# A change to a kernel

A Trainium2 kernel in raw Bass. Each change is traced through the code before it is run; then its result is given, and at the end why.

## The inputs

From the reference program:

~~~python
kernel_name = 'mk_adaln_d2_jaxref_r8_0b04e9'
~~~

The reference program's inputs, by name, type and shape:

~~~text
L0_attn_u: float32 [1, 1024, 256]
L0_attn_W_in: float32 [256, 1156]
L0_attn_conv_w: float32 [640, 4]
L0_attn_conv_b: float32 [640]
L0_attn_dt_bias: float32 [4]
L0_attn_A_log: float32 [4]
L0_attn_D: float32 [4]
L0_attn_norm_w: float32 [512]
L0_attn_W_out: float32 [512, 256]
L0_ffn_Wg: float32 [256, 8]
L0_ffn_W1: float32 [8, 256, 352]
L0_ffn_W3: float32 [8, 256, 352]
L0_ffn_W2: float32 [8, 352, 256]
L0_ffn_sw1: float32 [256, 352]
L0_ffn_sw3: float32 [256, 352]
L0_ffn_sw2: float32 [352, 256]
L0_c: float32 [1, 256]
L0_wmod: float32 [256, 1536]
L1_attn_w_qkv: float32 [5120, 256]
L1_attn_w_o: float32 [256, 2048]
L1_attn_q_norm_w: float32 [128]
L1_attn_q_norm_b: float32 [128]
L1_attn_k_norm_w: float32 [128]
L1_attn_k_norm_b: float32 [128]
L1_ffn_w_gate: float32 [256, 1024]
L1_ffn_w_up: float32 [256, 1024]
L1_ffn_w_down: float32 [1024, 256]
L1_c: float32 [1, 256]
L1_wmod: float32 [256, 1536]
~~~

## The kernel

This version passes the check below. Parts that the changes do not touch are left out, as marked.

~~~python
from contextlib import ExitStack
import concourse.bass as bass
import numpy as np
from concourse import mybir
ALU = mybir.AluOpType
ACT = mybir.ActivationFunctionType
F32 = mybir.dt.float32
BF16 = mybir.dt.bfloat16
F16 = mybir.dt.float16
U32 = mybir.dt.uint32
AX_X = mybir.AxisListType.X
P = 128
T = 1024
NT = T // P
D = 256
KD = D // P
DI = 512
NH = 4
NS = 64
E = 8
CAP = T // E
H = 352
KH = 3
HP = KH * P
HQ, HKV, DH = 16, 4, 128
REP = HQ // HKV
FF = 1024
MASKED = -1e30
NEVER = 4096.0
class PsumPlan:
    def __init__(self):
        self.turn = {}
        self.used = {}
    def add(self, job, slot):
        assert job not in self.turn, job
        self.turn[job] = (slot, self.used.get(slot, 0))
        self.used[slot] = self.used.get(slot, 0) + 1
MOE_HT_AT = {0: 5, 1: 7}
def layer0_jobs():
    jobs = [("modcol",), ("modrow", 0), ("modrow", 1)]
# ... lines 41 to 66 left out
BESIDE = {
# ... lines 68 to 84 left out
def layer1_steps():
    first = [("sh1", 1, 0), ("sh3", 1, 0), ("sh1", 1, 1), ("sh3", 1, 1), ("combine", 0), ("ln3", 0),
             ("sh1", 1, 2), ("sh3", 1, 2), ("combine", 1), ("h3T", 0), ("combine", 2), ("combine", 3),
             ("proj", 0, "k"), ("proj", 0, 0), ("proj", 0, "v"), ("eT", 0), ("shout", 4), ("rope", 0, "k"),
             ("shout", 5), ("proj", 0, 1), ("rope", 0, 0), ("qkT", 0, "k"), ("shout", 6), ("split", 0, "k"), ("proj", 0, 2),
             ("rope", 0, 1), ("qkT", 0, 0), ("shout", 7), ("proj", 0, 3), ("split", 0, 0), ("rope", 0, 2), ("qkT", 0, 1),
             ("gate", 0, 0), ("split", 0, 1), ("rope", 0, 3), ("combine", 4), ("qkT", 0, 2), ("split", 0, 2),
             ("combine", 5), ("qkT", 0, 3), ("split", 0, 3), ("combine", 6), ("combine", 7)]
    last = [("oT", 3), ("wo",), ("ln4",), ("h4T",), ("gu", 0), ("gu", 1), ("gu", 2), ("gu", 3),
            ("sparse",), ("hsT", 0), ("hsT", 1), ("down",)]
    steps = [(None, [work]) for work in first]
    for i in range(NT):
        for h in range(HQ):
            steps.append(((i, h), [(kind, i + di, *rest) for kind, di, *rest in BESIDE[h]
                                   if 0 <= i + di < NT]))
    return steps + [(None, [(kind, NT - 1, *rest)]) for kind, *rest in last]
AHEAD = 2
def after(att):
    i, h = att
    n = i * HQ + h + AHEAD
    return (n // HQ, n % HQ) if n < NT * HQ else None
def groups(i):
    return [range(j, min(j + 4, i + 1)) for j in range(0, i + 1, 4)]
W_SCALE = 2.0 ** 10
Q_SCALE, K_SCALE = 2.0 ** 7, 2.0 ** 4
S_UNSCALE = 1.0 / (Q_SCALE * K_SCALE)
PAIRS = ((0, 0), (1, 0), (0, 1))
W_ORDER = (8, 0, 9, 1, 2, 3, 4, 5, 6, 7)
W_PARTS = 2 * len(W_ORDER)
PSUM_OF = {"proj": "M", "gate": "M", "wo": "M", "gu": "M", "down": "M",
           "sh1": "M", "sh3": "M", "shout": "M",
           "h3T": "T", "h4T": "T", "eT": "T", "qkT": "T", "oT": "T", "hsT": "T"}
def layer1_jobs(steps):
    jobs = []
    turns = big = 0
    for att, beside in steps:
        if att == (0, 0):
            jobs += [(("S", 0, h), f"S{h % 2}") for h in range(AHEAD)]
        if att:
            for g in range(len(groups(att[0]))):
                jobs.append((("PT", *att, g), f"T{turns % 2}"))
                turns += 1
        if att and after(att):
            i, h = after(att)
            jobs.append((("S", i, h), f"S{h % 2}"))
        for work in beside:
            if work[0] in PSUM_OF:
                slot = PSUM_OF[work[0]]
                if slot == "T":
                    slot = f"T{turns % 2}"
                    turns += 1
                elif att is None:
                    slot = ("M", "O", "S0", "S1")[big % 4]
                    big += 1
                jobs.append((work, slot))
        if att:
            jobs.append((("O", *att), "O"))
    return jobs
def build(nc, consts_d, tables_d, vectors_d, x_d, W_in_d, W_out_d, Wg_d, W1_d, W3_d, W2_d, sw1_d,
          sw3_d, sw2_d, wmod0_d, wmod1_d, wqkv_d, wo_d, wgate_d, wup_d, wdown_d, out_d):
    xd_d = nc.dram_tensor("expert_rows", [E * CAP, D], F32, kind="Internal").ap()
    oe_d = nc.dram_tensor("expert_outputs", [E * CAP, D], F32, kind="Internal").ap()
    ctx = ExitStack()
    with ctx:
        def sb(name, words, dt=F32, parts=P):
            return ctx.enter_context(nc.sbuf_tensor(name, [parts, words], dt))
        def sem(name):
            return ctx.enter_context(nc.semaphore(name))
        consts = sb("consts", 512)
        ident, tri, stril = (consts[:, k * P:(k + 1) * P] for k in range(3))
        rank_weight, expert_base = consts[:, 384:448], consts[:, 448:512]
        rope_cos_sin = sb("rope_cos_sin", 2 * NT * 64)
        rope_cs = rope_cos_sin[:, :].rearrange("p (a i d) -> p a i d", a=2, i=NT)
        x = sb("x", NT * D)[:, :].rearrange("p (i d) -> p i d", i=NT)
        vectors = sb("vectors", 560)
# ... lines 160 to 186 left out
        class Region:
            def __init__(self, at, end):
                self.at, self.end = at, end
            def take(self, n):
                a = arena[:, self.at:self.at + n]
                self.at += n
                assert self.at <= self.end, (self.at, self.end)
                return a
        TAIL = 2 * E * KD * HP + 3 * KH * D
# ... lines 196 to 212 left out
        BT = xT[:, 4, :]
        CT = r.take(T)
# ... lines 215 to 217 left out
        Xdt, xD, M1, MT, Xs, S = (two(DI).rearrange("p b (h d) -> p b h d", h=NH) for _ in range(6))
# ... lines 219 to 259 left out
        oT = r.take(HQ * P).rearrange("p (h t) -> p h t", h=HQ)
        PT = two(512)
        gate = two(512)
# ... lines 263 to 268 left out
        r = Region(0, moe_acts)
        raws = [oT[:, 4 * n:4 * n + 4, :] for n in range(4)]
        ropeds = [pr[:, n // 2, n % 2 * 512:(n % 2 + 1) * 512].rearrange("p (h d) -> p h d", h=4) for n in range(4)]
        raw_of = lambda r_no: raws[r_no] if r_no < 4 else raw
# ... lines 273 to 276 left out
        t_i = r.take(512).rearrange("p (s h d) -> p s h d", s=2, h=4)
        assert r.at == NT * D
        rope_E = r.take(256).rearrange("p (qk d) -> p qk d", qk=2)
        eT = r.take(256).rearrange("p (qk t) -> p qk t", qk=2)
# ... lines 281 to 284 left out
        q_tt = two(4)
        nmax, rsum, rinv = r.take(4), r.take(4), r.take(4)
        r = Region(NT * D + KD * 512, moe_acts)
        osb = r.take(512)
        xn1.append(r.take(D))
        h3T.append(r.take(D))
        h3T = [t.bitcast(F16).rearrange("p (v k t) -> p v k t", v=2, k=KD) for t in h3T]
        h3_full = consts[:, 256:512].rearrange("p (k t) -> p k t", k=KD)
        sum_of = lambda r_no: raws[r_no] if r_no < 4 else roped
        nmax_scaled = small[:, 42:46]
        def qk_of(work):
            _, i, c = work
            if c == "k":
                return lambda v: kT[:, v, :, i * P:(i + 1) * P]
            return lambda v: qT[:, v, 4 * c:4 * c + 4, :]
        psum = ctx.enter_context(nc.psum_tensor("psum", [P, 8, 512], F32))
        steps = layer1_steps()
        plan = PsumPlan()
        for n, job in enumerate(layer0_jobs()):
            plan.add(job, n % 8)
        for job, slot in layer1_jobs(steps):
            plan.add(job, slot)
        BANK_OF = {"S0": 0, "S1": 2, "T0": 4, "T1": 5, "O": 6, "M": 7}
        filled = {s: sem(f"filled_{s}") for s in plan.used}
        drained = {s: sem(f"drained_{s}") for s in plan.used}
        def bank(job):
            slot = plan.turn[job][0]
            b = BANK_OF.get(slot, slot)
            if job[0] == "S":
                return psum[:, b:b + 2, :].rearrange("p b n -> p (b n)")
            return psum[:, b, :]
        def landed(eng, job):
            slot, n = plan.turn[job]
            eng.wait_ge(filled[slot], n + 1)
        def taken(eng, job):
            slot, n = plan.turn[job]
            eng.wait_ge(drained[slot], n + 1)
        def is_drained(job):
            return drained[plan.turn[job][0]]
        def is_filled(job):
            return filled[plan.turn[job][0]]
        ln_order = [("mix", i) for i in range(NT)] + [("moe", i) for i in range(NT)]
        for _, beside in steps:
            ln_order += [(w[0], w[1]) for w in beside if w[0] in ("ln3", "ln4")]
        ln_no = {key: n for n, key in enumerate(ln_order)}
        sparse_no = lambda i: i + 1
        rope_no = {}
        for i in range(NT):
            for c in ("k", 0, 1, 2, 3):
                rope_no[i, c] = len(rope_no)
        pt_no = {}
        for i in range(NT):
            for h in range(HQ):
                for g in range(len(groups(i))):
                    pt_no[i, h, g] = len(pt_no)
        pt_key = {n: key for key, n in pt_no.items()}
        names = ["consts", "tables", "vectors", "x", "W_in", "W_out", "Wg", "W1", "W3", "W2",
                 "sw", "wmod", "wo", "wffn", "xd_rows"]
# ... lines 343 to 374 left out
        gate_tanh, gate_ready = sem("gate_tanh"), sem("gate_ready")
# ... lines 376 to 379 left out
        def _(sp):
            sp.dma_start(consts[:, :], consts_d).then_inc(loaded["consts"], 16)
            sp.dma_start(vectors[:, :], vectors_d).then_inc(loaded["vectors"], 16)
            for l, w in enumerate((wmod0_d, wmod1_d)):
                sp.dma_start(wmod[:, l], w.rearrange("(k p) n -> p k n", p=P)).then_inc(loaded["wmod"], 16)
            sp.dma_start(x, x_d[0].rearrange("(i p) d -> p i d", p=P)).then_inc(loaded["x"], 16)
            sp.dma_start(W_in, W_in_d.rearrange("(k p) n -> p k n", p=P)).then_inc(loaded["W_in"], 16)
            sp.dma_start(W_out, W_out_d.rearrange("(k p) n -> p k n", p=P)).then_inc(loaded["W_out"], 16)
            sp.dma_start(Wg, Wg_d.rearrange("(k p) n -> p k n", p=P)).then_inc(loaded["Wg"], 16)
            sp.wait_ge(pool_init, 1)
            for w, w_d in ((sw1, sw1_d), (sw3, sw3_d)):
                sp.dma_start(w[:, :, 0:H], w_d.rearrange("(k p) h -> p k h", p=P)).then_inc(loaded["sw"], 16)
            sp.dma_start(sw2[:, 0:2, :], sw2_d[0:2 * P].rearrange("(k p) n -> p k n", p=P)).then_inc(loaded["sw"], 16)
            sp.dma_start(sw2[0:H - 2 * P, 2, :], sw2_d[2 * P:H]).then_inc(loaded["sw"], 16)
            sp.wait_ge(dve_init, 1)
            sp.dma_start(xd_d.rearrange("(e s) d -> s e d", e=E),
                         zeros.unsqueeze(1).to_broadcast([P, E, D])).then_inc(zeroed, 16)
            for e in range(E):
                sp.dma_start(W1[:, e, :, 0:H], W1_d[e].rearrange("(k p) h -> p k h", p=P)).then_inc(loaded["W1"], 16)
                sp.dma_start(W3[:, e, :, 0:H], W3_d[e].rearrange("(k p) h -> p k h", p=P)).then_inc(loaded["W3"], 16)
            sp.dma_start(rope_cos_sin[:, :], tables_d).then_inc(loaded["tables"], 16)
            sp.wait_ge(x_mixed, NT)
            sp.wait_ge(moe_free, 2)
            sp.wait_ge(pool_init, 2)
            for e in range(E):
                sp.dma_start(W2[:, e, 0:2, :], W2_d[e, 0:2 * P].rearrange("(k p) n -> p k n", p=P)).then_inc(loaded["W2"], 16)
                sp.dma_start(W2[0:H - 2 * P, e, 2, :], W2_d[e, 2 * P:H]).then_inc(loaded["W2"], 16)
            def load_w(n):
                if n >= 4:
                    sp.wait_ge(w_split, n - 3)
                cols = slice(W_ORDER[n // 2] * 512, (W_ORDER[n // 2] + 1) * 512)
                sp.dma_start(staged[n % 4], wqkv_d[n % 2 * P:(n % 2 + 1) * P, cols]).then_inc(w_full[n % 4], 16)
            for n in range(4):
                load_w(n)
            sp.wait_ge(scattered, 16 * NT)
            sp.dma_start(xd, xd_d.rearrange("(e s) d -> s e d", e=E)).then_inc(loaded["xd_rows"], 16)
            for n in range(4, W_PARTS):
                load_w(n)
            for i in range(NT):
                sp.wait_ge(gathered[i], 16)
            landed(sp, ("eout", E - 1))
            sp.dma_start(wo, wo_d.rearrange("(h p) n -> p h n", p=P)).then_inc(loaded["wo"], 16)
            sp.dma_start(wgate, wgate_d.rearrange("(k p) n -> p k n", p=P)).then_inc(loaded["wffn"], 16)
            sp.dma_start(wup, wup_d.rearrange("(k p) n -> p k n", p=P)).then_inc(loaded["wffn"], 16)
            sp.dma_start(wdown, wdown_d.rearrange("(k p) n -> p k n", p=P)).then_inc(loaded["wffn"], 16)
            for i in range(NT):
                sp.wait_ge(x_out, i + 1)
                sp.dma_start(out_d[0, i * P:(i + 1) * P, :], x[:, i, :]).then_inc(stored, 16)
            sp.wait_ge(stored, 16 * NT)
        @block.tensor
        def _(pe):
            order = iter(plan.turn)
            def claim(job):
                assert next(order) == job, job
                slot, n = plan.turn[job]
                if n:
                    pe.wait_ge(drained[slot], n)
                return bank(job)
            def mm(out, lhsT, rhs, start=True, stop=True):
                return nc.tensor.matmul(out, lhsT=lhsT, rhs=rhs, start=start, stop=stop)
            pe.wait_ge(sc_ready, 1)
# ... lines 441 to 456 left out
            def transpose_h(which, g):
                pe.wait_ge(ln_done, ln_no[which, 2 * g + 1] + 1)
                ps = claim(("hT", which, g))
                for k in range(KD):
                    for t in range(2):
                        last = nc.tensor.transpose(ps[:, k * D + t * P:k * D + (t + 1) * P],
                                                   xn[:, 2 * g + t, k * P:(k + 1) * P], ident)
                last.then_inc(is_filled(("hT", which, g)), 1)
# ... lines 465 to 487 left out
            def front(c):
# ... lines 489 to 498 left out
                mm(ps[:, 256:260], tri, a_dt(c))
                mm(ps[:, 260:264], ones[:, :], a_dt(c)).then_inc(is_filled(("misc", c)), 1)
                ps = claim(("seg", c))
                pe.wait_ge(m1_ready, c + 1)
# ... lines 503 to 505 left out
            def turn_yg(c):
                ps = claim(("ygT", c))
                pe.wait_ge(yg_ready, c + 1)
                for m in range(4):
                    last = nc.tensor.transpose(ps[:, m * P:(m + 1) * P], yg[:, c % 2, m, :], ident)
                last.then_inc(is_filled(("ygT", c)), 1)
            def mix_out(c):
                ps = claim(("mixout", c))
                taken(pe, ("ygT", c))
                for k in range(4):
                    last = mm(ps[:, 0:D], ygT[:, k, :], W_out[:, k, :], k == 0, k == 3)
                last.then_inc(is_filled(("mixout", c)), 1)
            pe.wait_ge(loaded["W_out"], 16)
            front(0)
            for c in range(NT):
# ... lines 521 to 524 left out
                else:
                    pe.wait_ge(pool_init, 1)
                mm(ps, CT[0:NS, cols], S[0:NS, c % 2].rearrange("p h d -> p (h d)")).then_inc(is_filled(("yoff", c)), 1)
                ps = claim(("ydiag", c))
                pe.wait_ge(mt_ready, c + 1)
# ... lines 530 to 535 left out
                pe.wait_ge(misc_act, c + 1)
                mm(ps[0:NS, :], B_tok[:, c % 2, :], Xs[:, c % 2].rearrange("p h d -> p (h d)")).then_inc(is_filled(("state", c)), 1)
                if c:
                    turn_yg(c - 1)
# ... lines 540 to 560 left out
            def shared_up(name, n, m):
                w = {"sh1": sw1, "sh3": sw3}[name]
                ps = claim((name, n, m))
                for k in range(KD):
                    last = mm(ps, w[:, k, m * P:(m + 1) * P], hT[:, n, k, :], k == 0, k == KD - 1)
                last.then_inc(is_filled((name, n, m)), 1)
            def shared_down(i):
                taken(pe, ("sh3", i // 4, KH - 1))
                ps = claim(("shout", i))
                for m in range(KH):
                    last = mm(ps[:, 0:D], hs[i // 4][:, m, i % 4 * P:(i % 4 + 1) * P], sw2[:, m, :], m == 0, m == KH - 1)
                last.then_inc(is_filled(("shout", i)), 1)
            pe.wait_ge(loaded["sw"], 64)
            for m in range(KH):
                shared_up("sh1", 0, m)
                shared_up("sh3", 0, m)
                if m == 0:
                    ps = claim(("rank",))
                    pe.wait_ge(oh_ready, 1)
                    mm(ps[:, 0:64], tri, route[:, 2, :], True, False)
                    mm(ps[:, 0:64], ones[:, :], route[:, 3, :], False, True).then_inc(is_filled(("rank",)), 1)
            for i in range(4):
                shared_down(i)
# ... lines 584 to 591 left out
            def expert_up(e):
                pe.wait_ge(loaded["W1"], 16 * E)
                pe.wait_ge(loaded["W3"], 16 * E)
                taken(pe, ("xdT", e // 2))
                for name, w in (("e1", W1), ("e3", W3)):
                    ps = claim((name, e))
                    for m in range(KH):
                        for k in range(KD):
                            last = mm(ps[:, m * P:(m + 1) * P], w[:, e, k, m * P:(m + 1) * P],
                                      xdT[:, k, e, :], k == 0, k == KD - 1)
                    last.then_inc(is_filled((name, e)), 1)
# ... lines 603 to 614 left out
            def scores(i, h):
                ps = claim(("S", i, h))
                g = h // REP
                pe.wait_ge(qk_split, rope_no[i, g] + 1)
                n = (i + 1) * P
                for at in range(0, n, 512):
                    end = min(at + 512, n)
                    for a, b in PAIRS:
                        mm(ps[:, at:end], qT[:, a, h, :], kT[:, b, g, at:end], (a, b) == PAIRS[0],
                           end < n and (a, b) == PAIRS[-1])
                mm(ps[:, i * P:n], ident_h[:, :], mask_h[:, :], False, True).then_inc(is_filled(("S", i, h)), 1)
            def project(job, chunk):
                i = job[1]
                pe.wait_ge(h3_split, i + 1)
                if i == 0:
                    pe.wait_ge(w_split, 2 * W_ORDER.index(chunk) + 2)
                ps = claim(job)
                for k in range(KD):
                    for a, b in PAIRS:
                        last = mm(ps, h3T[i % 2][:, a, k, :], wqkv[:, chunk, b, k, :], k == 0 and (a, b) == PAIRS[0],
                                  k == KD - 1 and (a, b) == PAIRS[-1])
                last.then_inc(is_filled(job), 1)
            def beside_pe(work):
# ... lines 638 to 648 left out
                elif kind == "h4T":
# ... lines 650 to 653 left out
                    last.then_inc(is_filled(work), 1)
                elif kind == "proj":
                    project(work, {"k": 8, "v": 9}.get(rest[0], rest[0]))
                elif kind == "gate":
                    project(work, 4 + rest[0])
                elif kind == "eT":
                    pe.wait_ge(tab_ready, i + 1)
                    ps = claim(work)
                    for a in range(2):
                        last = nc.tensor.transpose(ps[:, a * P:(a + 1) * P], rope_E[:, a, :], ident)
                    last.then_inc(is_filled(work), 1)
                elif kind == "qkT":
                    r_no = rope_no[i, rest[0]]
                    pe.wait_ge(rope_r, r_no + 1)
                    pe.wait_ge(rope_i, r_no + 1)
                    ps = claim(work)
                    for a in range(4):
                        last = nc.tensor.transpose(ps[:, a * P:(a + 1) * P], roped_of(r_no)[:, a, :], ident)
                    last.then_inc(is_filled(work), 1)
                elif kind == "oT":
                    g = rest[0]
                    taken(pe, ("O", i, 4 * g + 3))
                    ps = claim(work)
                    for a in range(4):
                        last = nc.tensor.transpose(ps[:, a * P:(a + 1) * P], osb[:, a * P:(a + 1) * P], ident)
                    last.then_inc(is_filled(work), 1)
                elif kind == "wo":
                    if i == 0:
                        pe.wait_ge(loaded["wo"], 16)
                    for g in range(4):
                        taken(pe, ("oT", i, g))
                    ps = claim(work)
                    for h in range(HQ):
                        last = mm(ps[:, 0:D], oT[:, h, :], wo[:, h, :], h == 0, h == HQ - 1)
                    last.then_inc(is_filled(work), 1)
                elif kind == "gu":
                    c = rest[0]
                    if i == 0 and c == 0:
                        pe.wait_ge(loaded["wffn"], 48)
                    taken(pe, ("h4T", i))
                    w = (wgate, wup)[c % 2]
                    ps = claim(work)
                    for k in range(KD):
                        last = mm(ps, h4T[:, k, :], w[:, k, c // 2 * 512:(c // 2 + 1) * 512], k == 0, k == KD - 1)
                    last.then_inc(is_filled(work), 1)
                elif kind == "hsT":
                    g = rest[0]
                    pe.wait_ge(sparse_ready, sparse_no(i))
                    ps = claim(work)
                    for a in range(4):
                        b = 4 * g + a
                        last = nc.tensor.transpose(ps[:, a * P:(a + 1) * P], sg[:, b * P:(b + 1) * P], ident)
                    last.then_inc(is_filled(work), 1)
                elif kind == "down":
                    for g in range(2):
                        taken(pe, ("hsT", i, g))
                    ps = claim(work)
                    for m in range(FF // P):
                        last = mm(ps[:, 0:D], hsT[:, m, :], wdown[:, m, :], m == 0, m == FF // P - 1)
                    last.then_inc(is_filled(work), 1)
            for att, beside in steps:
                if att == (0, 0):
                    for h in range(AHEAD):
                        scores(0, h)
                if att:
                    i, h = att
                    taken(pe, ("S", i, h))
                    for g, js in enumerate(groups(i)):
                        ps = claim(("PT", i, h, g))
                        for a, j in enumerate(js):
                            last = nc.tensor.transpose(ps[:, a * P:(a + 1) * P], pr[:, h % 2, j * P:(j + 1) * P], ident)
                        last.then_inc(is_filled(("PT", i, h, g)), 1)
                if att and after(att):
                    scores(*after(att))
                for work in beside:
                    beside_pe(work)
                if att:
                    ps = claim(("O", i, h))
                    if h == 0:
                        taken(pe, ("proj", i, "v"))
                    for g, js in enumerate(groups(i)):
                        taken(pe, ("PT", i, h, g))
                        for a, j in enumerate(js):
                            last = mm(ps[:, 0:DH], PT[:, pt_no[i, h, g] % 2, a * P:(a + 1) * P],
                                      v[:, j, h // REP * DH:(h // REP + 1) * DH], j == 0, j == i)
                    last.then_inc(is_filled(("O", i, h)), 1)
            assert next(order, None) is None
        @block.scalar
        def _(eng):
            marks = [0]
            def mark(ins):
                marks[0] += 1
                ins.then_inc(act, 1)
            def own():
                eng.wait_ge(act, marks[0])
            ac = nc.scalar.activation
            eng.wait_ge(loaded["vectors"], 16)
            ac(small[:, 0:4], c_cols, ACT.Silu).then_inc(sc_ready, 1)
            def h_modulated(which, g, shift, scale):
                job = ("hT", which, g)
                landed(eng, job)
                for k in range(KD):
                    last = ac(hT[:, g // 2, k, g % 2 * D:(g % 2 + 1) * D], bank(job)[:, k * D:(k + 1) * D], ACT.Identity,
                              bias=mod_col[:, shift + k:shift + k + 1], scale=mod_col[:, scale + k:scale + k + 1])
                last.then_inc(is_drained(job), 1)
# ... lines 759 to 761 left out
            def conv_act(n, m):
                if (n, m) == (0, 0):
                    eng.wait_ge(pool_init, 1)
                job = ("xbc", n, m)
                landed(eng, job)
                ac(xc[:, m, 3 + n * 512:3 + (n + 1) * 512], bank(job), ACT.Copy).then_inc(conv_in, 1)
                ac(xT[:, m, n * 512:(n + 1) * 512], bank(job), ACT.Copy, scale=conv_w[:, m, 3:4]).then_inc(is_drained(job), 1)
            def conv_silu_act(n, m):
                cols = slice(n * 512, (n + 1) * 512)
                eng.wait_ge(conv_done, 5 * n + m + 1)
                if m < 4:
                    ac(xT[:, m, cols], xT[:, m, cols], ACT.Silu, bias=conv_b[:, m:m + 1]).then_inc(conv_silu, 1)
                else:
                    ac(BT[0:NS, cols], xT[0:NS, m, cols], ACT.Silu, bias=conv_b[0:NS, m:m + 1])
                    ac(CT[0:NS, cols], xT[NS:P, m, cols], ACT.Silu, bias=conv_b[NS:P, m:m + 1]).then_inc(conv_silu, 1)
# ... lines 777 to 819 left out
            def shared_act(n, m):
                if m >= 2:
                    taken(eng, ("sh3", n, m - 2))
                elif n:
                    taken(eng, ("e3", E - 1))
                landed(eng, ("sh1", n, m))
                ac(s1_of(n, m), bank(("sh1", n, m)), ACT.Silu).then_inc(is_drained(("sh1", n, m)), 1)
            for m in range(KH):
                shared_act(0, m)
            def w_hi_half(n):
                eng.wait_ge(w_full[n % 4], 16 * (n // 4 + 1))
                ac(wqkv[:, W_ORDER[n // 2], 0, n % 2, :], staged[n % 4], ACT.Copy, scale=W_SCALE).then_inc(w_hi, 1)
# ... lines 832 to 840 left out
            def expert_act(e):
                if e >= 2:
                    taken(eng, ("e3", e - 2))
                landed(eng, ("e1", e))
                ac(se[:, e % 2, :], bank(("e1", e))[:, 0:HP], ACT.Silu).then_inc(is_drained(("e1", e)), 1)
# ... lines 846 to 855 left out
            def softmax(i, h):
                no = i * HQ + h
                n = (i + 1) * P
                b = no % 4
                eng.wait_ge(maxed, no + 1)
                ac(nmax_scaled[:, b:b + 1], nmax[:, b:b + 1], ACT.Copy, scale=S_UNSCALE).then_inc(max_scaled, 1)
                eng.wait_ge(max_scaled, no + 1)
                landed(eng, ("S", i, h))
                if no >= 2:
                    pi, ph = divmod(no - 2, HQ)
                    landed(eng, ("PT", pi, ph, len(groups(pi)) - 1))
                if no >= 4:
                    taken(eng, ("O", *divmod(no - 4, HQ)))
                ac(pr[:, h % 2, 0:n], bank(("S", i, h))[:, 0:n], ACT.Exp, bias=nmax_scaled[:, b:b + 1],
                   scale=S_UNSCALE, accum_out=rsum[:, no % 4:no % 4 + 1]).then_inc(is_drained(("S", i, h)), 1)
            def beside_act(work):
                kind, i, *rest = work
# ... lines 873 to 909 left out
                elif kind == "gate":
# ... lines 911 to 914 left out
                    landed(eng, work)
                    ac(gate[:, no % 2, :], ps, ACT.Tanh, scale=0.5 / W_SCALE).then_inc(is_drained(work), 1)
                elif kind == "eT":
                    if i:
# ... lines 919 to 921 left out
                elif kind == "oT":
# ... lines 923 to 925 left out
                    landed(eng, work)
                    ac(oT[:, 4 * g:4 * g + 4, :], ps.rearrange("p (h t) -> p h t", h=4), ACT.Copy).then_inc(is_drained(work), 1)
                elif kind == "gu" and rest[0] % 2 == 0:
                    half = rest[0] // 2
# ... lines 930 to 939 left out
            for att, beside in steps:
# ... lines 941 to 943 left out
                if att:
# ... lines 945 to 949 left out
                    landed(eng, ("PT", i, h, 0))
                    ac(PT[:, no % 2, 0:n], bank(("PT", i, h, 0))[:, 0:n], ACT.Copy).then_inc(is_drained(("PT", i, h, 0)), 1)
                if att and after(att):
                    softmax(*after(att))
# ... lines 954 to 956 left out
        def _(eng):
            marks = [0]
            def mark(ins):
                marks[0] += 1
                ins.then_inc(dve, 1)
            def own():
                eng.wait_ge(dve, marks[0])
            ts, tt, stt = nc.vector.tensor_scalar, nc.vector.tensor_tensor, nc.vector.scalar_tensor_tensor
            nc.vector.memset(ones[:, :], 1.0)
            nc.vector.memset(half_neg[:, :], -0.5)
            nc.vector.memset(zeros, 0.0).then_inc(dve_init, 1)
            eng.wait_ge(dve_init, 1)
            eng.wait_ge(loaded["consts"], 16)
# ... lines 970 to 977 left out
            def stats(key, i):
                if key == "moe":
                    eng.wait_ge(x_mixed, i + 1)
                s = ln_no[key, i] % 4
                if ln_no[key, i] >= 4:
                    eng.wait_ge(ln_done, ln_no[key, i] - 3)
                mark(nc.vector.bn_stats(ln_st[:, s, :], x[:, i, :]))
                own()
                nc.vector.bn_aggr(ln_mv[:, s, :], ln_st[:, s, :]).then_inc(ln_stats, 1)
            def normalise(key, i, out):
                n = ln_no[key, i]
                eng.wait_ge(ln_scaled, n + 1)
                eng.wait_ge(ln_stats, n + 1)
                ts(out, x[:, i, :], ln_mv[:, n % 4, 0:1], ln_rstd[:, n % 4:n % 4 + 1],
                   ALU.subtract, ALU.mult).then_inc(ln_done, 1)
# ... lines 993 to 1001 left out
            mc = mod_col[:, :].rearrange("p (s v k) -> p s v k", s=4, v=2)
            ts(mc[:, :, 1, :], mc[:, :, 1, :], 1.0, None, ALU.add).then_inc(is_drained(("modcol",)), 1)
            for l in range(2):
                job = ("modrow", l)
                landed(eng, job)
                nc.vector.tensor_copy(g_row[:, l, :], bank(job)).then_inc(is_drained(job), 1)
                taken(eng, job)
                mark(stt(g_abs, g_row[:, l, :], -1.0, g_row[:, l, :], ALU.mult, ALU.max))
# ... lines 1010 to 1012 left out
                own()
                stt(g_row[:, l, :], g_row[:, l, :], -1.0, g_abs, ALU.add, ALU.mult).then_inc(g_ready, 1)
                eng.wait_ge(g_ready, l + 1)
            job = ("dt",)
# ... lines 1017 to 1021 left out
            taken(eng, job)
            stt(dtb[:, 1, :], dtb[:, 0, :], -1.0, dtb[:, 0, :], ALU.mult, ALU.max).then_inc(dt_abs, 1)
            def conv(n, m):
                eng.wait_ge(conv_in, 5 * n + m + 1)
                taken(eng, ("xbc", n, m))
                acc = xT[:, m, n * 512:(n + 1) * 512]
                for j in range(3):
                    ins = stt(acc, xc[:, m, n * 512 + j:n * 512 + j + 512], conv_w[:, m, j:j + 1], acc, ALU.mult, ALU.add)
                    if j < 2:
                        mark(ins)
                        own()
                ins.then_inc(conv_done, 1)
# ... lines 1034 to 1055 left out
            eng.wait_ge(a_exp, 1)
            stt(d3(10), d3(9), -1.0, bc8(small[:, 4:8]), ALU.mult, ALU.mult).then_inc(dt_ready, 1)
            def over_heads(t):
                return t.unsqueeze(1).to_broadcast([P, NH, P])
# ... lines 1060 to 1072 left out
            def turn_yg(c):
                job = ("ygT", c)
                landed(eng, job)
                if c == 0:
                    eng.wait_ge(zeroed, 16)
                tt(ygT, bank(job).rearrange("p (k t) -> p k t", k=4), norm_w.unsqueeze(2).to_broadcast([P, 4, P]),
                   ALU.mult).then_inc(is_drained(job), 1)
            def mix_out(c):
                job = ("mixout", c)
                landed(eng, job)
                eng.wait_ge(yg_rstd, c + 1)
                stt(xtmp[:, :], bank(job)[:, 0:D], small[:, 24 + c:25 + c], g_row[:, 0, 0:D], ALU.mult, ALU.mult).then_inc(is_drained(job), 1)
                taken(eng, job)
                tt(x[:, c, :], x[:, c, :], xtmp[:, :], ALU.add).then_inc(x_mixed, 1)
# ... lines 1087 to 1132 left out
            taken(eng, job)
            nc.vector.tensor_copy(rt8[:, 8, :], rt8[:, 0, :]).then_inc(route_d, 1)
            own()
            mark(tt(route[:, 0, :], route[:, 0, :], rank_weight, ALU.mult))
# ... lines 1137 to 1169 left out
            mark(nc.vector.tensor_copy(slot_u[:, 0, :], rt8[:, 6, :]))
            ts(slot_u[:, 1, :], rt8[:, 6, :], float(E * CAP - 1), None, ALU.min).then_inc(route_done, 1)
            def shared_units(n, m):
                job = ("sh3", n, m)
                landed(eng, job)
                taken(eng, ("sh1", n, m))
                tt(hs[n][:, m, :], bank(job), s1_of(n, m), ALU.mult).then_inc(is_drained(job), 1)
            added = {"shared": 0, "moe": 0}
            def xtmp_free():
                for counter, n in ((x_shared, added["shared"]), (x_moe, added["moe"])):
                    if n:
                        eng.wait_ge(counter, n)
            def shared_add(i):
                job = ("shout", i)
                landed(eng, job)
                xtmp_free()
                tt(xtmp[:, :], bank(job)[:, 0:D], g_row[:, 0, D:2 * D], ALU.mult).then_inc(is_drained(job), 1)
                taken(eng, job)
                tt(x[:, i, :], x[:, i, :], xtmp[:, :], ALU.add).then_inc(x_shared, 1)
                added["shared"] += 1
            def combine(i):
                eng.wait_ge(gathered[i], 16)
                xtmp_free()
                assert added["shared"] > i
                mark(stt(xtmp[:, :], og[:, i, :], rt8[:, 7, i:i + 1], g_row[:, 0, D:2 * D], ALU.mult, ALU.mult))
                own()
                tt(x[:, i, :], x[:, i, :], xtmp[:, :], ALU.add).then_inc(x_moe, 1)
                added["moe"] += 1
# ... lines 1198 to 1201 left out
            def w_lo_half(n):
                eng.wait_ge(w_hi, n + 1)
                hi, lo = (wqkv[:, W_ORDER[n // 2], v, n % 2, :] for v in range(2))
                stt(lo, staged[n % 4], W_SCALE, hi, ALU.mult, ALU.subtract).then_inc(w_split, 1)
            for n in range(4):
                w_lo_half(n)
# ... lines 1208 to 1219 left out
            def row_max(i, h):
                no = i * HQ + h
                landed(eng, ("S", i, h))
                if no >= 4:
                    taken(eng, ("S", *divmod(no - 4, HQ)))
                nc.vector.reduce_max(nmax[:, no % 4:no % 4 + 1], bank(("S", i, h))[:, 0:(i + 1) * P], AX_X,
                                     negate=True).then_inc(maxed, 1)
            def beside_dve(work):
# ... lines 1228 to 1285 left out
                elif kind == "gu":
# ... lines 1287 to 1289 left out
                    if c % 2 == 0:
                        eng.wait_ge(gu_tanh, 2 * i + c // 2 + 1)
                        if i:
                            landed(eng, ("hsT", i - 1, 1))
                        stt(sg[:, cols], tb[:, cols], 1.0, ps, ALU.add, ALU.mult).then_inc(is_drained(work), 1)
                    else:
                        taken(eng, ("gu", i, c - 1))
                        tt(sg[:, cols], sg[:, cols], ps, ALU.mult).then_inc(is_drained(work), 1)
                elif kind == "sparse":
                    taken(eng, ("gu", i, 3))
                    if i:
                        landed(eng, ("down", i - 1))
                    mark(stt(tb[:, :], sg[:, :], -1.0, sg[:, :], ALU.mult, ALU.max))
                    own()
                    a4 = tb[:, :].rearrange("p (g a b) -> p g a b", a=2, b=2)
# ... lines 1305 to 1314 left out
                    mark(tt(sp_[1], c12, c13, ALU.add))
                    mark(tt(sp_[2], c02, c12, ALU.add))
                    mark(tt(sp_[3], c03, c13, ALU.add))
                    own()
                    mark(tt(sp_[0], sp_[0], c03, ALU.add))
                    mark(tt(sp_[1], sp_[1], c01, ALU.subtract))
                    mark(tt(sp_[2], sp_[2], c23, ALU.subtract))
                    mark(tt(sp_[3], sp_[3], c23, ALU.add))
                    own()
                    for j, (op, at) in enumerate(((ALU.is_ge, 1.5), (ALU.is_ge, 0.5), (ALU.is_lt, 0.5), (ALU.is_lt, 1.5))):
                        last = stt(h4[:, :, j], sp_[j], at, h4[:, :, j], op, ALU.mult)
                    last.then_inc(sparse_ready, 1)
                elif kind == "down":
                    landed(eng, work)
                    eng.wait_ge(x_att, i + 1)
                    stt(xtmp[:, :], ps[:, 0:D], 0.5, g_row[:, 1, D:2 * D], ALU.mult, ALU.mult).then_inc(is_drained(work), 1)
                    taken(eng, work)
                    tt(x[:, i, :], x[:, i, :], xtmp[:, :], ALU.add).then_inc(x_out, 1)
            for att, beside in steps:
                if att == (0, 0):
                    for h in range(AHEAD):
                        row_max(0, h)
                if att:
                    i, h = att
                    no = i * HQ + h
                    g = h // 4
                    if i >= 4:
                        n_pt = pt_no[i, h, 1]
                        landed(eng, ("O", *pt_key[n_pt - 2][:2]))
                        n = len(groups(i)[1]) * P
                        landed(eng, ("PT", i, h, 1))
                        nc.vector.tensor_copy(PT[:, n_pt % 2, 0:n], bank(("PT", i, h, 1))[:, 0:n]).then_inc(is_drained(("PT", i, h, 1)), 1)
                if att and after(att):
                    row_max(*after(att))
                for work in beside:
                    beside_dve(work)
                if att:
                    taken(eng, ("S", i, h))
                    mark(nc.vector.reciprocal(rinv[:, no % 4:no % 4 + 1], rsum[:, no % 4:no % 4 + 1]))
                    own()
                    eng.wait_ge(gate_ready, 4 * i + g + 1)
                    if h % 4 == 0 and 4 * i + g:
                        landed(eng, ("oT", *divmod(4 * i + g - 1, 4)))
                    landed(eng, ("O", i, h))
                    col = slice(h % 4 * P, (h % 4 + 1) * P)
                    stt(osb[:, col], bank(("O", i, h))[:, 0:DH], rinv[:, no % 4:no % 4 + 1],
                        gate[:, g % 2, col], ALU.mult, ALU.mult).then_inc(is_drained(("O", i, h)), 1)
        @block.gpsimd
        def _(eng):
            marks = [0]
            def mark(ins):
                marks[0] += 1
                ins.then_inc(pool, 1)
            def own():
                eng.wait_ge(pool, marks[0])
            ts, tt = nc.gpsimd.tensor_scalar, nc.gpsimd.tensor_tensor
            nc.gpsimd.memset(W1[:, :, :, H:HP], 0.0)
            nc.gpsimd.memset(W3[:, :, :, H:HP], 0.0)
            nc.gpsimd.memset(sw1[:, :, H:HP], 0.0)
            nc.gpsimd.memset(S[0:NS, 0], 0.0)
            mark(nc.gpsimd.memset(sw3[:, :, H:HP], 0.0))
            own()
            mark(nc.gpsimd.memset(sw2[H - 2 * P:P, 2, :], 0.0))
            own()
            nc.gpsimd.memset(xc[:, :, 0:3], 0.0).then_inc(pool_init, 1)
            def inv_sqrt(out, in_, tmp, mul, eps, n):
                mark(ts(tmp, in_, mul, eps, ALU.mult, ALU.add))
                own()
                return tt(out, tmp, half_neg[:, 0:n], ALU.pow)
            def scale_ln(n):
                s = n % 4
                eng.wait_ge(ln_stats, n + 1)
                inv_sqrt(ln_rstd[:, s:s + 1], ln_mv[:, s, 1:2], ln_t[:, s:s + 1], 1.0, 1e-5, 1).then_inc(ln_scaled, 1)
# ... lines 1388 to 1390 left out
            def over_p(t):
                return t.unsqueeze(2).to_broadcast([P, NH, P])
            def front(c):
                b = c % 2
                if c >= 2:
                    landed(eng, ("seg", c - 2))
                tt(M1[:, b], stril.unsqueeze(1).to_broadcast([P, NH, P]), over_p(a_dt(c)), ALU.mult).then_inc(m1_ready, 1)
                taken(eng, ("xtok", c))
                if c >= 2:
                    taken(eng, ("ydiag", c - 2))
                    eng.wait_ge(xs_ready, c - 1)
                tt(xD[:, b], x_sb[:, b], over_p(d_skip), ALU.mult).then_inc(xdt_ready, 1)
                tt(Xdt[:, b], x_sb[:, b], over_p(dtb[:, 9, c * NH:(c + 1) * NH]), ALU.mult).then_inc(xdt_ready, 1)
# ... lines 1404 to 1429 left out
            for i in range(NT):
                nc.gpsimd.indirect_dma_start(
                    out=xd_d, out_offset=bass.IndirectOffsetOnAxis(ap=slot_u[:, 0, i:i + 1], axis=0),
                    in_=xn[:, i, :], in_offset=None, bounds_check=E * CAP - 1, oob_is_err=False).then_inc(scattered, 16)
            eng.wait_ge(w_split, W_PARTS)
            eng.wait_ge(oe_stored, 16 * E)
# ... lines 1436 to 1466 left out
            def beside_pool(work):
# ... lines 1468 to 1497 left out
                elif kind == "gate":
                    no = 4 * i + rest[0]
                    taken(eng, work)
                    ts(gate[:, no % 2, :], gate[:, no % 2, :], 0.5, 0.5, ALU.mult, ALU.add).then_inc(gate_ready, 1)
            for att, beside in steps:
                for work in beside:
                    beside_pool(work)
def shape_constants():
# ... lines 1506 to 1509 left out
    rank_weight = np.tile(np.arange(E, 0, -1), NT)[None].repeat(P, 0).astype(np.float32)
    base = np.tile(np.arange(E) * CAP, NT)[None].repeat(P, 0).astype(np.float32)
# ... lines 1512 to 1517 left out
def kernel(**inputs):
# ... lines 1519 to 1547 left out
    args = [nc.dram_tensor(name, t.shape, mybir.dt.from_np(t.dtype), kind="ExternalInput").ap()
            for name, t in arrays.items()]
    out = nc.dram_tensor("out", (1, T, D), mybir.dt.float32, kind="ExternalOutput").ap()
# ... lines 1551 to 1553 left out
~~~

## The check

Each version is built for the chip and then run in the instruction-level simulator with its race detector on. The run must end, and the outputs must be finite and agree with the reference within bounds. A version can fail by a data race, a semaphore race, a deadlock, NaN or inf, wrong values, a read of memory that it has not written, or a refusal by the build. The simulator fills memory that was never written with NaN and refuses most reads of bytes that still belong to an earlier tile. The race detector takes semaphore waits and drains, with what follows from them, as order. Queue order serves between TensorE's matmuls and transposes, except in the row-tile case below; on another engine it does not order a compute instruction's write after an earlier compute instruction's read, whatever the distance. It also counts as data races, when nothing orders them, two engines on one PSUM bank and 32-partition quadrant, reads included; two matmuls from different row tiles of one tiling mode into one bank and quadrant; and two Pool instructions in which different Q7 cores both read or both write the same 16 partitions, the cores being counted from each operand's start partition. A wait on an engine's compute instruction covers its earlier compute instructions. Most reads of SBUF or PSUM bytes last written under another tensor's name are refused, padding included.

## Change 1, to the kernel above

~~~diff
--- before.py
+++ after.py
@@ -117,6 +117,7 @@
 def layer1_jobs(steps):
     jobs = []
     turns = big = 0
+    before = None
     for att, beside in steps:
         if att == (0, 0):
             jobs += [(("S", 0, h), f"S{h % 2}") for h in range(AHEAD)]
@@ -127,6 +128,9 @@
         if att and after(att):
             i, h = after(att)
             jobs.append((("S", i, h), f"S{h % 2}"))
+        if before:
+            jobs.append((("O", *before), f"O{before[1] % 2}"))
+        before = att
         for work in beside:
             if work[0] in PSUM_OF:
                 slot = PSUM_OF[work[0]]
@@ -134,11 +138,9 @@
                     slot = f"T{turns % 2}"
                     turns += 1
                 elif att is None:
-                    slot = ("M", "O", "S0", "S1")[big % 4]
+                    slot = ("M", "S0", "S1")[big % 3]
                     big += 1
                 jobs.append((work, slot))
-        if att:
-            jobs.append((("O", *att), "O"))
     return jobs
 def build(nc, consts_d, tables_d, vectors_d, x_d, W_in_d, W_out_d, Wg_d, W1_d, W3_d, W2_d, sw1_d,
           sw3_d, sw2_d, wmod0_d, wmod1_d, wqkv_d, wo_d, wgate_d, wup_d, wdown_d, out_d):
@@ -304,7 +306,7 @@
             plan.add(job, n % 8)
         for job, slot in layer1_jobs(steps):
             plan.add(job, slot)
-        BANK_OF = {"S0": 0, "S1": 2, "T0": 4, "T1": 5, "O": 6, "M": 7}
+        BANK_OF = {"S0": 0, "S1": 2, "T0": 4, "T1": 5, "O0": 6, "O1": 6, "M": 7}
         filled = {s: sem(f"filled_{s}") for s in plan.used}
         drained = {s: sem(f"drained_{s}") for s in plan.used}
         def bank(job):
@@ -312,6 +314,9 @@
             b = BANK_OF.get(slot, slot)
             if job[0] == "S":
                 return psum[:, b:b + 2, :].rearrange("p b n -> p (b n)")
+            if job[0] == "O":
+                at = job[2] % 2 * 256
+                return psum[:, b, at:at + DH]
             return psum[:, b, :]
         def landed(eng, job):
             slot, n = plan.turn[job]
@@ -672,7 +677,8 @@
                     last.then_inc(is_filled(work), 1)
                 elif kind == "oT":
                     g = rest[0]
-                    taken(pe, ("O", i, 4 * g + 3))
+                    for h in (4 * g + 2, 4 * g + 3):
+                        taken(pe, ("O", i, h))
                     ps = claim(work)
                     for a in range(4):
                         last = nc.tensor.transpose(ps[:, a * P:(a + 1) * P], osb[:, a * P:(a + 1) * P], ident)
@@ -711,6 +717,17 @@
                     for m in range(FF // P):
                         last = mm(ps[:, 0:D], hsT[:, m, :], wdown[:, m, :], m == 0, m == FF // P - 1)
                     last.then_inc(is_filled(work), 1)
+            def values(i, h):
+                ps = claim(("O", i, h))
+                if h == 0:
+                    taken(pe, ("proj", i, "v"))
+                for g, js in enumerate(groups(i)):
+                    taken(pe, ("PT", i, h, g))
+                    for a, j in enumerate(js):
+                        last = mm(ps, PT[:, pt_no[i, h, g] % 2, a * P:(a + 1) * P],
+                                  v[:, j, h // REP * DH:(h // REP + 1) * DH], j == 0, j == i)
+                last.then_inc(is_filled(("O", i, h)), 1)
+            before = None
             for att, beside in steps:
                 if att == (0, 0):
                     for h in range(AHEAD):
@@ -725,18 +742,11 @@
                         last.then_inc(is_filled(("PT", i, h, g)), 1)
                 if att and after(att):
                     scores(*after(att))
+                if before:
+                    values(*before)
+                before = att
                 for work in beside:
                     beside_pe(work)
-                if att:
-                    ps = claim(("O", i, h))
-                    if h == 0:
-                        taken(pe, ("proj", i, "v"))
-                    for g, js in enumerate(groups(i)):
-                        taken(pe, ("PT", i, h, g))
-                        for a, j in enumerate(js):
-                            last = mm(ps[:, 0:DH], PT[:, pt_no[i, h, g] % 2, a * P:(a + 1) * P],
-                                      v[:, j, h // REP * DH:(h // REP + 1) * DH], j == 0, j == i)
-                    last.then_inc(is_filled(("O", i, h)), 1)
             assert next(order, None) is None
         @block.scalar
         def _(eng):
@@ -1330,14 +1340,26 @@
                     stt(xtmp[:, :], ps[:, 0:D], 0.5, g_row[:, 1, D:2 * D], ALU.mult, ALU.mult).then_inc(is_drained(work), 1)
                     taken(eng, work)
                     tt(x[:, i, :], x[:, i, :], xtmp[:, :], ALU.add).then_inc(x_out, 1)
+            def gated_output(i, h):
+                no = i * HQ + h
+                g = h // 4
+                taken(eng, ("S", i, h))
+                mark(nc.vector.reciprocal(rinv[:, no % 4:no % 4 + 1], rsum[:, no % 4:no % 4 + 1]))
+                own()
+                eng.wait_ge(gate_ready, 4 * i + g + 1)
+                if h % 4 == 0 and 4 * i + g:
+                    landed(eng, ("oT", *divmod(4 * i + g - 1, 4)))
+                landed(eng, ("O", i, h))
+                col = slice(h % 4 * P, (h % 4 + 1) * P)
+                stt(osb[:, col], bank(("O", i, h)), rinv[:, no % 4:no % 4 + 1],
+                    gate[:, g % 2, col], ALU.mult, ALU.mult).then_inc(is_drained(("O", i, h)), 1)
+            before = None
             for att, beside in steps:
                 if att == (0, 0):
                     for h in range(AHEAD):
                         row_max(0, h)
                 if att:
                     i, h = att
-                    no = i * HQ + h
-                    g = h // 4
                     if i >= 4:
                         n_pt = pt_no[i, h, 1]
                         landed(eng, ("O", *pt_key[n_pt - 2][:2]))
@@ -1346,19 +1368,11 @@
                         nc.vector.tensor_copy(PT[:, n_pt % 2, 0:n], bank(("PT", i, h, 1))[:, 0:n]).then_inc(is_drained(("PT", i, h, 1)), 1)
                 if att and after(att):
                     row_max(*after(att))
+                if before:
+                    gated_output(*before)
+                before = att
                 for work in beside:
                     beside_dve(work)
-                if att:
-                    taken(eng, ("S", i, h))
-                    mark(nc.vector.reciprocal(rinv[:, no % 4:no % 4 + 1], rsum[:, no % 4:no % 4 + 1]))
-                    own()
-                    eng.wait_ge(gate_ready, 4 * i + g + 1)
-                    if h % 4 == 0 and 4 * i + g:
-                        landed(eng, ("oT", *divmod(4 * i + g - 1, 4)))
-                    landed(eng, ("O", i, h))
-                    col = slice(h % 4 * P, (h % 4 + 1) * P)
-                    stt(osb[:, col], bank(("O", i, h))[:, 0:DH], rinv[:, no % 4:no % 4 + 1],
-                        gate[:, g % 2, col], ALU.mult, ALU.mult).then_inc(is_drained(("O", i, h)), 1)
         @block.gpsimd
         def _(eng):
             marks = [0]
~~~

### Trace

**Step 1. The diff, hunk by hunk.**
- `layer1_jobs`: the O job of one head moves to the next step, after that step's S job and before its beside work. Its slot becomes `O{h % 2}`.
- Big jobs outside attention rotate over M, S0 and S1.
- `BANK_OF`: O0 and O1 both map to bank 6. `filled` and `drained` gain one semaphore each in net.
- `bank`: an O job gets columns 0..127 (even h) or 256..383 (odd h) of bank 6.
- PE `oT`: two waits, on heads 4g+2 and 4g+3.
- PE `values`: the O matmuls, run one step late.
- DVE `gated_output`: the reciprocal and the gated multiply, run one step late after `row_max`.

**Step 2. Does PE claim in the plan's order?** The plan at a step with `att` gives PT groups, S of `after(att)`, O of `before`, then beside. PE runs the PT transposes, `scores(*after(att))`, `values(*before)`, then `beside_pe`.
- First trip, (0,0): `before` is None, so there is no O.
- Middle trip, (2,5): O(2,4) comes after S(2,7), on both sides.
- After (7,15): the first step of `last` has `att` None and `before` (7,15), so O(7,15) precedes `("oT", 3)`. In the step after that `before` is None.

The orders agree and the `assert next(order) == job` holds. All 128 O jobs are present.

**Step 3. Operands and accumulation.** `bank(("O", i, h))` is 128 fp32 columns of one bank, and `values` passes it whole; DVE passes the same 128 columns. At h odd the range is 256..383 of 512, so nothing leaves the bank. Does the start flag of O(h+1) spoil O(h)? The Trainium skill's PSUM page says `first_mm` clears the bits of the whole bank but not the data. O(h) has issued all its matmuls before O(h+1) starts, so its finished sums stay. No value fault here.

**Step 4. Does `oT` still see all of osb?** Heads 4g and 4g+2 share one O slot, and 4g+1 and 4g+3 the other. Waiting for `drained` at the turns of 4g+2 and 4g+3 covers the earlier turn of each parity. Closed by `for h in (4 * g + 2, 4 * g + 3): taken(pe, ("O", i, h))`.

**Step 5. Can the delay lock up?** Number heads n = 16i+h. At i ≥ 4 the DVE copy of PT(n,1) waits for `landed` on the key of `n_pt - 2`, which is O(n-1). PE issues `values(n-1)` in step n after PT(n) and `scores(n+2)`. The latter needs the drain of S(n), done by the softmax issued in step n-2. `values(n-1)` needs PT(n-1) drained, which ACT and DVE did in step n-1. Nothing there waits on the DVE copy of step n, so the printed part moves. `softmax(n+2)` in step n waits for O(n-2) drained, and DVE's `gated_output(n-2)` is in step n-1. No cycle shows. The lines before the ACT copy of PT and in the gate branch are left out.

**Step 6. Is the rotation of rinv/rsum safe?** `rsum` has four columns, and the exp of head n+4 waits for O(n) to be drained, which follows the read of `rsum`. Closed by `taken(eng, ("O", *divmod(no - 4, HQ)))`.

**Step 7. May PE write one half of bank 6 while DVE reads the other?** The two accesses are the matmuls of `values(n)`, in PE's step n+1, and the `stt(osb[:, col], bank(("O", i, h)), ...)` of `gated_output(n-1)`, in DVE's step n. Both span 128 partitions, so all four quadrants of bank 6 are shared. The PSUM page says the collision goes by bank and quadrant, disjoint columns included.

Which waits could order them? Take n = 5 at i = 2, head numbers relative to row 2 (so 4 and 5).
- `claim(("O", 2, 5))` waits on `drained["O1"]`. O1 has had 8 turns in each of rows 0 and 1, and heads 1 and 3 in row 2, so its turn is 18 and the wait is for 18, meaning O(2,3) is drained. O(2,4) is on O0 and is not in that count.
- `taken(pe, ("PT", 2, 5, 0))` is the ACT copy in step 5. Its DVE history through `softmax` is at most `row_max` of head 6, issued in DVE's step 4. That precedes `gated_output(2,3)` of that step, and `gated_output(2,4)` comes a step later still.
- `taken(pe, ("S", 2, 6))` is the exp of head 6, which waits on the same `row_max`.
- `claim` of S(2,8) waits on the drain of S(2,6), the same exp.
- PT(2,6) claims a T bank, so it waits for a drain from two T turns back.

None of the first four implies `gated_output(2,4)` has read. The removed layout had a single slot O whose claim waited for the previous head's drain; that wait now reaches two heads back.

**Step 8. Could the T claim or the beside work close it everywhere?** A T job drained by DVE in step n comes after `gated_output(n-1)`, so a PT claim in step n+1 could order some heads. The BESIDE table and the DVE branches are left out. The row count, though, is bounded: a row's T jobs are h3T, eT, five qkT, four oT, h4T and two hsT, 14 in all, and printed lines show ACT draining oT. With 16 heads some steps have no DVE-drained T job. In those, PT(n+1) waits for older drains only.

At i ≥ 4, PT(n,1) is drained by a DVE copy, but that copy is issued before `row_max(n+2)` and `gated_output(n-1)` of the same step. It covers `gated_output(n-2)` only. After an oT, PE waits for heads 4g+2 and 4g+3, which orders group ends and leaves the pairs inside a group.

**Step 9. The rotation of big jobs.** The banks 7, 0 and 2 are used earlier in turn than before. Their handover from layer 0's integer slots rests on unprinted lines, so nothing is concluded there. Bank 6 is now untouched by `first` work.

**Step 10. Weighing.** Order, values and slot counts hold. The parity split of O inside one bank leaves matmuls of head n unordered with the DVE read of head n-1 for many heads. That is a bank conflict, which the detector counts as a data race on any schedule. Deadlock and wrong values have no supporting line. Forecast: a data race on PSUM bank 6.

Verdict before the run: it fails with a data race (chance of passing: 5 in 100).

### Result

The version failed with a data race.

~~~text
PsumBankConflict: PSUM bank conflict (core 0): DVE READ(psum) and the earlier PE WRITE(psum) both use PSUM bank 6, partitions 0-31, and nothing orders them: the earlier instruction is PE instruction #633 and engine DVE is only synchronized with PE instructions through #619.
Prior Instruction I-1161 :  PE Matmult wait:S[drained_T0]>=5 out=[dt.float32@psum_set+3328:[[4096, 128], [1, 128]]] in=[dt.float32@arena_set+18448:[[46566, 128], [1, 128]], dt.float32@arena_set+29200:[[46566, 128], [1, 128]]] start_tensor_calc=True stop_tensor_calc=True tile_size=(128, 128) tile_position=(0, 0)  update:S[filled_O1]++1
Current Instruction I-8606 : DVE TensorScalarPtr wait:S[filled_O0]>=1 out=[dt.float32@arena_set+3072:[[46566, 128], [1, 128]]] in=[dt.float32@psum_set+3072:[[4096, 128], [1, 128]], dt.float32@arena_set+2904:[[46566, 128], [1, 1]], dt.float32@arena_set+29712:[[46566, 128], [1, 128]]] op0=AluOpType.mult reverse0=False op1=AluOpType.mult reverse1=False apply_transpose=False is_tensor_scalar_addr=False is_scalar_tensor_tensor=True is_tensor_tensor_scan=False negate_second_output=False  update:S[drained_O0]++1
~~~

## Trying a fix

Step 7 found it. O(0,1) writes offset 3328, bank 6 columns 256 on (`filled_O1`), against the DVE read of O(0,0) at 3072; DVE knows PE only through #619, not #633. `values` must wait for the previous head's drain: all eight banks are assigned.

~~~diff
--- before.py
+++ after.py
@@ -720,4 +720,6 @@
             def values(i, h):
                 ps = claim(("O", i, h))
+                if i or h:
+                    taken(pe, ("O", *divmod(i * HQ + h - 1, HQ)))
                 if h == 0:
                     taken(pe, ("proj", i, "v"))
~~~

Each O matmul now follows the DVE read of the previous head, and each read follows `landed`, so bank 6 has one user at a time. The delayed step and both halves stay. The drain awaited in PE's step n+1 comes from DVE's step n, whose printed inputs PE issued by then. The remaining risk is a cycle through the unprinted `BESIDE` placement of `oT` or gate work, or a fault of the change hidden until now; neither looks likely. Chance of passing: 80 in 100.

The patched version passed the check.

The run confirms that the added wait removes the race and closes no cycle; the patched version was not run on a chip. The patch cures the fault with no more order than bank 6 needs. It gives up overlapping a head's O matmuls with the DVE read of the head before, so the two column halves no longer buy anything. Moving odd heads to another bank, such as M's with M's slot, is untested.

## Why change 1 failed

The deciding rule is in the check and on the Trainium skill's PSUM page: a conflict goes by bank and quadrant, so disjoint columns do not help. Before the change every O job had the single slot `"O"`, and `if n: pe.wait_ge(drained[slot], n)` in `claim` made each head wait until the previous one was drained.

The PSUM page says a TensorE write overlapping a VectorE access there raises `PSUM_COLLISION` and reads mostly return wrong data. On a chip the fault would show whenever the two accesses overlap in time; not run.

The trace in hindsight. The forecast was right, and step 7 decided it. It worked on heads 4 and 5 of row 2, where the wait for 18 recounts correctly; the message shows heads 0 and 1 of row 0, where O1's first claim waits for no drain at all.

Step 8 is false in "a row's T jobs are ... 14 in all": those are the beside jobs (1+1+5+4+1+2); PT adds 16 per row for i < 4 and 32 after, on the same T slots. So "some steps have no DVE-drained T job" can hold only for i < 4, where ACT drains PT; from i = 4 on, DVE drains PT(n,1) in every step, but before `gated_output(n-1)`, as the step's next paragraph says. The step's opening statement, that a T job drained by DVE in step n comes after `gated_output(n-1)`, is therefore false for those PT copies and holds only for beside jobs. The conclusion survives.

Steps 5, 7 and 8 lean partly on left-out ACT, DVE or BESIDE lines. The failing run settles step 7's doubt for the first pair only: no hidden wait ordered it. The patched version ran to the end with one more PE wait and the same delay, so no cycle of step 5's kind arose there. It also passed with step 9's rotation of big jobs unchanged, so that rotation caused no failure in the check.

To carry over. When a PSUM slot is split into two with their own semaphores, check whether they still share a bank and quadrant; if so, each write through one slot must also be ordered, by a wait of its own or by what follows from another, after the last earlier read of the other slot by another engine, also on a slot's first turn if the other has been used.
